# A change to a kernel

A Trainium2 kernel in Tile. Each change is traced through the code before it is run; then its result is given, and at the end why.

## The inputs

From the reference program:

~~~python
kernel_name = 'mk_gps_d2_gnn_r32_340c74'
~~~

The reference program's inputs, by name, type and shape:

~~~text
x: float32 [3125, 256]
src: int32 [50000]
dst: int32 [50000]
edge_attr_2: float32 [50000, 2]
edge_weight: float32 [50000]
L0_gnn_weight: float32 [256, 256]
L0_gnn_bias: float32 [256]
L0_mix_t: float32 [4]
L0_mix_w_qkv: float32 [256, 384]
L0_mix_mem_kv: float32 [2, 4, 32, 4]
L0_mix_w_out: float32 [128, 256]
L0_mix_b_out: float32 [256]
L0_mix_g_out: float32 [256]
L0_mix_g_pre: float32 [256]
L0_ffn_Wr: float32 [256, 8]
L0_ffn_W1s: float32 [256, 1024]
L0_ffn_b1s: float32 [1024]
L0_ffn_W2s: float32 [1024, 256]
L0_ffn_b2s: float32 [256]
L0_ffn_W1p: float32 [8, 256, 1024]
L0_ffn_b1p: float32 [8, 1024]
L0_ffn_W2p: float32 [8, 1024, 256]
L0_ffn_b2p: float32 [8, 256]
L1_gnn_W_forward: float32 [64, 256]
L1_gnn_W_reverse: float32 [64, 256]
L1_gnn_attn_forward: float32 [1, 4, 64]
L1_mix_Wqkv: float32 [1536, 256]
L1_mix_Wout: float32 [256, 512]
L1_mix_bout: float32 [256]
L1_ffn_W_gat: float32 [256, 16]
L1_ffn_att_src: float32 [4, 4]
L1_ffn_att_dst: float32 [4, 4]
L1_ffn_b_gat: float32 [16]
L1_ffn_ln_gamma: float32 [16]
L1_ffn_ln_beta: float32 [16]
L1_ffn_W1: float32 [4, 256, 512]
L1_ffn_b1: float32 [4, 512]
L1_ffn_W2: float32 [4, 512, 256]
L1_ffn_b2: float32 [4, 256]
L1_ffn_edge_index: int32 [2, 32768]
~~~

## The kernel

This version passes the check below. Parts that the changes do not touch are left out, as marked.

~~~python
from contextlib import ExitStack
import concourse.bass as bass
import concourse.tile as tile
from concourse import mybir
from concourse.masks import make_identity
from concourse._compat import with_exitstack
F32 = mybir.dt.float32
I32 = mybir.dt.int32
AF = mybir.ActivationFunctionType
OP = mybir.AluOpType
AX = mybir.AxisListType
PSUM = bass.MemoryType.PSUM
DRAM = bass.MemoryType.DRAM
N = 3125
D = 256
P = 125
NT = 25
CHUNKS = ((0, 4), (4, 4), (8, 4), (12, 4), (16, 3), (19, 3), (22, 3))
E = 50000
NJ = 391
LAST = E - 127 * NJ
GROUP = 8
TABLES = 4
LN_EPS = 1e-5
BIG = 1e30
def gather(nc, out, table, idx):
    nc.gpsimd.indirect_dma_start(
        out=out, out_offset=None, in_=table,
        in_offset=bass.IndirectOffsetOnAxis(ap=idx, axis=0))
def scatter(nc, table, idx, rows, add=False):
    kw = {"compute_op": OP.add} if add else {}
    nc.gpsimd.indirect_dma_start(
        out=table, out_offset=bass.IndirectOffsetOnAxis(ap=idx, axis=0),
        in_=rows, in_offset=None, **kw)
def row_bcast(ap, parts):
    return bass.AP(tensor=ap.tensor, offset=ap.offset, ap=[[0, parts], [1, ap.size()]])
def rows_of(table):
    return table.rearrange("(p t) d -> p t d", p=P)
class Kernel:
    def __init__(self, ctx, tc, a, out):
        self.tc, self.nc, self.a, self.out = tc, tc.nc, a, out
        self.const = ctx.enter_context(tc.tile_pool(name="const", bufs=1))
        self.dram = ctx.enter_context(tc.tile_pool(name="dram", bufs=1, space=DRAM))
    def constants(self):
        nc, a, c = self.nc, self.a, self.const
        self.x = c.tile([P, NT, D], F32, name="x")
        for t0, n in CHUNKS:
            nc.sync.dma_start(self.x[:, t0:t0 + n, :], rows_of(a["x"])[:, t0:t0 + n, :])
        self.ident = c.tile([128, 128], F32, name="ident")
        make_identity(nc, self.ident)
        self.below = c.tile([128, 128], F32, name="below")
        nc.gpsimd.memset(self.below, 1.0)
        nc.gpsimd.affine_select(out=self.below, in_=self.below, compare_op=OP.is_gt, fill=0.0,
                                base=0, pattern=[[-1, 128]], channel_multiplier=1)
        self.spare = c.tile([128, 1], F32, name="spare")
        nc.gpsimd.iota(self.spare, pattern=[[0, 1]], base=N, channel_multiplier=1,
                       allow_small_or_imprecise_dtypes=True)
        self.eps = c.tile([128, 1], F32, name="eps")
        nc.vector.memset(self.eps, LN_EPS)
        self.ones = c.tile([128, 1], F32, name="ones")
        nc.vector.memset(self.ones, 1.0)
        names = (("L0_ffn_b1s", 8), ("L0_ffn_b1p", 64), ("L1_ffn_b1", 16), ("L0_mix_g_pre", 2))
        total = sum(n for _, n in names)
        self.cols = c.tile([128, total], F32, name="cols")
        self.col_at = {}
        with self.tc.tile_pool(name="c_s", bufs=1) as sp, \
                self.tc.tile_pool(name="c_p", bufs=1, space=PSUM) as pp:
            st = sp.tile([total, 128], F32, name="c_st")
            r = 0
            for name, n in names:
                v = a[name]
                flat = bass.AP(tensor=v.tensor, offset=v.offset, ap=[[128, n], [1, 128]])
                nc.sync.dma_start(st[r:r + n, :], flat)
                self.col_at[name] = r
                r += n
            pt = pp.tile([128, total], F32, name="c_pt")
            nc.tensor.transpose(pt, st, self.ident[:total, :total])
            nc.vector.tensor_copy(self.cols, pt)
    def col(self, name, i):
        j = self.col_at[name] + i
        return self.cols[:, j:j + 1]
    def bcast(self, pool, name, parts=P):
        v = self.a[name]
        t = pool.tile([parts, v.size()], F32, name="b_" + name)
        self.nc.sync.dma_start(t, row_bcast(v, parts))
        return t
    def layernorm(self, pool, psum, tag, xT, xn=None):
        nc = self.nc
        st = pool.tile([P, NT, 6], F32, name="ln_st" + tag)
        mv = pool.tile([P, NT, 2], F32, name="ln_mv" + tag)
        rs = pool.tile([P, NT], F32, name="ln_rs" + tag)
        for t0, n in CHUNKS:
            s = slice(t0, t0 + n)
            for t in range(t0, t0 + n):
                nc.vector.bn_stats(st[:, t, :], self.x[:, t, :])
                nc.vector.bn_aggr(mv[:, t, :], st[:, t, :])
            nc.scalar.activation(rs[:, s], mv[:, s, 1], AF.Sqrt, bias=self.eps[:P])
            nc.vector.reciprocal(rs[:, s], rs[:, s])
            if xn is not None:
                row = xn[:, s, :]
            else:
                row = pool.tile([P, 4, D], F32, name="ln_row" + tag, bufs=2)
            for i in range(n):
                t = t0 + i
                nc.vector.tensor_scalar(row[:, i, :], self.x[:, t, :], mv[:, t, 0:1], rs[:, t:t + 1],
                                        op0=OP.subtract, op1=OP.mult)
            for k in range(2):
                pt = psum.tile([128, 4, P], F32, name="ln_pt")
                for i in range(n):
                    nc.tensor.transpose(pt[:, i, :], row[:, i, k * 128:(k + 1) * 128],
                                        self.ident[:P, :P])
                nc.scalar.copy(xT[:, k, t0 * P:(t0 + n) * P],
                               pt[:, :n, :].rearrange("p a b -> p (a b)"))
    def token_matmul(self, out, xT, t, w):
        for k in range(2):
            self.nc.tensor.matmul(out, xT[:, k, t * P:(t + 1) * P], w[:, k, :],
                                  start=(k == 0), stop=(k == 1))
    def edge_column(self, pool, ap, dtype, name, width=1):
        nc = self.nc
        t = pool.tile([128, NJ, width], dtype, name=name)
        nc.vector.memset(t, 0)
        head = bass.AP(tensor=ap.tensor, offset=ap.offset, ap=[[NJ * width, 127], [1, NJ * width]])
        tail = bass.AP(tensor=ap.tensor, offset=ap.offset + 127 * NJ * width,
                       ap=[[LAST * width, 1], [1, LAST * width]])
        nc.sync.dma_start(t[:127].rearrange("p j w -> p (j w)"), head)
        nc.sync.dma_start(t[127:128, :LAST, :].rearrange("p j w -> p (j w)"), tail)
        return t if width > 1 else t.rearrange("p j w -> p (j w)")
    def same_target(self, pool, psum, ps_name, idx_f, j0, n, weight=None, room=GROUP):
        nc = self.nc
        S = pool.tile([128, room, 128], F32, name="S", bufs=2)
        cnt = pool.tile([128, room], F32, name="cnt", bufs=2)
        for i0 in range(0, n, 4):
            m = min(4, n - i0)
            pt = psum.tile([128, 4, 128], F32, name=ps_name)
# ... lines 135 to 137 left out
            for i in range(m):
# ... lines 139 to 145 left out
                junk = pool.tile([128, 128], F32, name="junk", bufs=2)
# ... lines 147 to 150 left out
        off = pool.tile([128, room], F32, name="off", bufs=2)
        nc.vector.scalar_tensor_tensor(off[:, :n], idx_f[:, j0:j0 + n], self.spare, cnt[:, :n],
                                       op0=OP.subtract, op1=OP.mult)
        target = pool.tile([128, room], I32, name="target", bufs=3)
        nc.vector.tensor_sub(target[:, :n], idx_f[:, j0:j0 + n], off[:, :n])
        return S, target
    def layer0_mix(self):
        nc, tc, a = self.nc, self.tc, self.a
        with ExitStack() as c:
            big = c.enter_context(tc.tile_pool(name="l0", bufs=1))
            ed = c.enter_context(tc.tile_pool(name="l0e", bufs=1))
            ps_t = c.enter_context(tc.tile_pool(name="l0pt", bufs=2, space=PSUM))
            ps_m = c.enter_context(tc.tile_pool(name="l0pm", bufs=2, space=PSUM))
            ps_a = c.enter_context(tc.tile_pool(name="l0pa", bufs=2, space=PSUM))
            ps_c = c.enter_context(tc.tile_pool(name="l0pc", bufs=1, space=PSUM))
            wg = big.tile([128, 2, D], F32, name="wg")
# ... lines 167 to 170 left out
            wqkv = big.tile([128, 2, 384], F32, name="wqkv")
            nc.sync.dma_start(wqkv, a["L0_mix_w_qkv"].rearrange("(k p) m -> p k m", p=128))
            wout = big.tile([128, D], F32, name="wout")
            nc.sync.dma_start(wout, a["L0_mix_w_out"])
            mem = big.tile([128, 2, 4], F32, name="mem")
# ... lines 176 to 180 left out
            ymix = big.tile([P, NT, D], F32, name="ymix")
            nc.vector.memset(ymix, 0.0)
            zrow = big.tile([128, D], F32, name="zrow")
            nc.vector.memset(zrow, 0.0)
            tabs = []
            for k in range(TABLES):
                tab = self.dram.tile([N + 128, D], F32, name=f"acc0_{k}")
# ... lines 188 to 190 left out
            xn = big.tile([P, NT, D], F32, name="xn")
            xT = big.tile([128, 2, N], F32, name="xT0")
            self.layernorm(big, ps_a, "0", xT, xn)
            sup = self.dram.tile([N, D], F32, name="support")
            for t0, n in CHUNKS:
                st = ed.tile([P, 4, D], F32, name="sup_st", bufs=2)
                for i in range(n):
                    pm = ps_a.tile([P, D], F32, name="ln_pt")
# ... lines 199 to 201 left out
            src_f = ed.tile([128, NJ], F32, name="e_srcf")
            nc.vector.tensor_copy(src_f, src)
            def edges(j0):
                n = min(GROUP, NJ - j0)
                S, target = self.same_target(ed, ps_t, "ptgt", src_f, j0, n, wgt)
                for i in range(n):
                    j = j0 + i
                    g = ed.tile([128, D], F32, name="msg", bufs=6)
                    gather(nc, g, sup[:], dst[:, j:j + 1])
                    pm = ps_m.tile([128, D], F32, name="pmsg")
                    nc.tensor.matmul(pm, S[:, i, :], g, start=True, stop=True)
                    v = ed.tile([128, D], F32, name="summed", bufs=6)
                    nc.scalar.copy(v, pm)
                    scatter(nc, tabs[j % TABLES][:], target[:, i:i + 1], v, add=True)
# ... lines 216 to 221 left out
            qkv = big.tile([P, NT, 384], F32, name="qkv")
            for t in range(NT):
                pm = ps_a.tile([P, 384], F32, name="ln_pt")
# ... lines 225 to 227 left out
            kmx = big.tile([P, 128], F32, name="kmx")
            nc.vector.tensor_reduce(kmx, k_.rearrange("p t d -> p d t"), AX.X, OP.max)
            pt = ps_a.tile([128, P], F32, name="ln_pt")
            nc.tensor.transpose(pt, kmx, self.ident[:P, :P])
            kcol = big.tile([128, 2], F32, name="kcol")
            nc.vector.tensor_reduce(kcol[:, 0:1], pt, AX.X, OP.max)
            nc.vector.tensor_reduce(kcol[:, 1:2], mem[:, 0, :], AX.X, OP.max)
            kmax = big.tile([128, 2], F32, name="kmax")
            nc.vector.tensor_tensor(kmax[:, 0:1], kcol[:, 0:1], kcol[:, 1:2], OP.max)
            nc.vector.tensor_scalar(kmax[:, 1:2], kmax[:, 0:1], -1.0, None, op0=OP.mult)
            pt = ps_a.tile([P, 128], F32, name="ln_pt")
            nc.tensor.transpose(pt, kmax[:, 0:1].to_broadcast([128, P]), self.ident)
            kb = big.tile([P, 128], F32, name="kb")
# ... lines 241 to 243 left out
            kv_mem = big.tile([128, 2, 4], F32, name="kv_mem")
            nc.scalar.activation(kv_mem[:, 0, :], mem[:, 0, :], AF.Exp, bias=kmax[:, 1:2])
            nc.vector.tensor_copy(kv_mem[:, 1, :], mem[:, 1, :])
            memT = big.tile([4, 2, 128], F32, name="memT")
            for i in range(2):
                pt = ps_a.tile([4, 128], F32, name="ln_pt")
# ... lines 250 to 252 left out
            qs = big.tile([P, NT, 4], F32, name="qs")
# ... lines 254 to 256 left out
            qz = big.tile([P, NT, 4], F32, name="qz")
# ... lines 258 to 260 left out
            pc = ps_c.tile([128, 128], F32, name="pctx")
            pd = ps_c.tile([128, 1], F32, name="pden")
# ... lines 263 to 267 left out
            ctxT = big.tile([128, 128], F32, name="ctxT")
# ... lines 269 to 272 left out
            den = big.tile([128, 1], F32, name="den")
            nc.vector.reciprocal(den, pd)
            pm = ps_a.tile([128, D], F32, name="ln_pt")
            nc.tensor.matmul(pm, ctxT, wout, start=True, stop=True)
            cw = big.tile([128, D], F32, name="cw")
            nc.vector.tensor_scalar(cw, pm, den, 32.0 ** -0.5, op0=OP.mult, op1=OP.mult)
            for t0, n in CHUNKS:
                pt = ps_a.tile([128, 4, P], F32, name="ln_pt")
                for i in range(n):
                    nc.tensor.transpose(pt[:, i, :], q[:, t0 + i, :], self.ident[:P, :P])
                qT = ed.tile([128, 4, P], F32, name="qT", bufs=2)
                nc.scalar.copy(qT[:, :n, :], pt[:, :n, :])
                for i in range(n):
                    pm = ps_a.tile([P, D], F32, name="ln_pt")
# ... lines 287 to 295 left out
            for t0, n in CHUNKS:
                s = slice(t0, t0 + n)
                for tab in tabs:
                    r = ed.tile([P, 4, D], F32, name="sup_st", bufs=2)
                    nc.sync.dma_start(r[:, :n, :], rows_of(tab[:N])[:, s, :])
                    nc.vector.tensor_add(self.x[:, s, :], self.x[:, s, :], r[:, :n, :])
    def inverse_norm(self, pool, work, x, tag):
        nc = self.nc
        r = pool.tile([P, NT], F32, name="rn" + tag)
        for t in range(NT):
            sq = work.tile([P, D], F32, name="sq", bufs=2)
            nc.scalar.activation(sq, x[:, t, :], AF.Square, accum_out=r[:, t:t + 1])
        nc.scalar.activation(r, r, AF.Sqrt)
        nc.vector.tensor_scalar(r, r, 1e-12, None, op0=OP.max)
        nc.vector.reciprocal(r, r)
        nc.vector.tensor_scalar(r, r, float(D) ** 0.5, None, op0=OP.mult)
        return r
    def top_two(self, pool, v, ne, tag):
        nc = self.nc
        tie = pool.tile([P, ne, ne], F32, name="tie" + tag)
        nc.gpsimd.memset(tie, 1.0)
        nc.gpsimd.affine_select(out=tie, in_=tie, compare_op=OP.is_gt, fill=0.0, base=0,
                                pattern=[[1, ne], [-1, ne]], channel_multiplier=0)
        mask = pool.tile([P, NT, ne], F32, name="mask" + tag)
        rank = pool.tile([P, NT, ne], F32, name="rank" + tag)
        for t0 in range(0, NT, 5):
            s = slice(t0, t0 + 5)
            shape = [P, 5, ne, ne]
            gt = pool.tile(shape, F32, name="gt" + tag)
            eq = pool.tile(shape, F32, name="eq" + tag)
# ... lines 326 to 332 left out
        nc.vector.tensor_scalar(mask, rank, 2.0, None, op0=OP.is_lt)
        return mask
    def softmax_parts(self, pool, v, ne, tag):
        nc = self.nc
        mx = pool.tile([P, NT], F32, name="sm_mx" + tag)
        nc.vector.tensor_reduce(mx, v, AX.X, OP.max)
        ex = pool.tile([P, NT, ne], F32, name="sm_ex" + tag)
        nc.vector.tensor_sub(ex, v, mx[:, :, None].to_broadcast([P, NT, ne]))
        nc.scalar.activation(ex, ex, AF.Exp)
        return ex
    def normalise(self, pool, v, ne, tag):
        nc = self.nc
        z = pool.tile([P, NT], F32, name="nz" + tag)
        nc.vector.tensor_reduce(z, v, AX.X, OP.add)
        nc.vector.reciprocal(z, z)
        nc.vector.tensor_mul(v, v, z[:, :, None].to_broadcast([P, NT, ne]))
    def layer0_ffn(self):
        nc, tc, a = self.nc, self.tc, self.a
        NE, FC = 8, 8
        with ExitStack() as c:
            big = c.enter_context(tc.tile_pool(name="f0", bufs=1))
            wp = c.enter_context(tc.tile_pool(name="f0w", bufs=2))
            hp = c.enter_context(tc.tile_pool(name="f0h", bufs=2))
            ps_a = c.enter_context(tc.tile_pool(name="f0pa", bufs=2, space=PSUM))
            ps_h = c.enter_context(tc.tile_pool(name="f0ph", bufs=3, space=PSUM))
            ps_y = c.enter_context(tc.tile_pool(name="f0py", bufs=3, space=PSUM))
            wr = big.tile([128, 2, NE], F32, name="wr")
            nc.sync.dma_start(wr, a["L0_ffn_Wr"].rearrange("(k p) e -> p k e", p=128))
            b2 = big.tile([NE + 1, D], F32, name="b2")
            nc.sync.dma_start(b2[:NE, :], a["L0_ffn_b2p"])
            nc.sync.dma_start(b2[NE:, :], a["L0_ffn_b2s"][None, :])
            def weights(e):
                w1 = wp.tile([128, 2, FC * 128], F32, name="w1")
                w2 = wp.tile([128, FC, D], F32, name="w2")
                s1, s2 = (a["L0_ffn_W1s"], a["L0_ffn_W2s"]) if e < 0 else \
                    (a["L0_ffn_W1p"][e], a["L0_ffn_W2p"][e])
                nc.sync.dma_start(w1, s1.rearrange("(k p) f -> p k f", p=128))
                nc.sync.dma_start(w2, s2.rearrange("(c p) m -> p c m", p=128))
                return w1, w2
            xT = big.tile([128, 2, N], F32, name="xT1")
            with tc.tile_pool(name="f0l", bufs=1) as lp:
                self.layernorm(lp, ps_a, "1", xT)
            lg = big.tile([P, NT, NE], F32, name="lg")
            pl = ps_a.tile([P, NT, NE], F32, name="ln_pt")
# ... lines 377 to 382 left out
            gate = big.tile([P, NT, NE + 1], F32, name="gate")
# ... lines 384 to 387 left out
            gT = big.tile([NE + 1, N], F32, name="gT")
            for t0, n in CHUNKS:
                pt = ps_a.tile([NE + 1, 4, P], F32, name="ln_pt")
# ... lines 391 to 394 left out
            def hidden(e, w1, t0, n):
                h = hp.tile([128, FC, 4 * P], F32, name="h")
                for f in range(FC):
                    ph = ps_h.tile([128, 4 * P], F32, name="ph")
                    for k in range(2):
                        nc.tensor.matmul(ph[:, :n * P], w1[:, k, f * 128:(f + 1) * 128],
                                         xT[:, k, t0 * P:(t0 + n) * P], start=(k == 0), stop=(k == 1))
                    b = self.col("L0_ffn_b1s", f) if e < 0 else self.col("L0_ffn_b1p", e * FC + f)
                    nc.scalar.activation(h[:, f, :n * P], ph[:, :n * P], AF.Gelu, bias=b)
                return h
            def output(e, w2, t0, n, h):
                for i in range(n):
                    t = t0 + i
                    py = ps_y.tile([P, D], F32, name="py")
                    if e < 0:
                        nc.tensor.matmul(py, gT[:, t * P:(t + 1) * P], b2, start=True, stop=False)
                    for f in range(FC):
                        nc.tensor.matmul(py, h[:, f, i * P:(i + 1) * P], w2[:, f, :],
                                         start=(e >= 0 and f == 0), stop=(f == FC - 1))
                    if e < 0:
                        nc.vector.tensor_add(self.x[:, t, :], self.x[:, t, :], py)
                    else:
                        nc.vector.scalar_tensor_tensor(self.x[:, t, :], py, gate[:, t, e:e + 1],
                                                       self.x[:, t, :], op0=OP.mult, op1=OP.add)
            pending = None
            for e in range(-1, NE):
                w1, w2 = weights(e)
                for t0, n in CHUNKS:
                    h = hidden(e, w1, t0, n)
                    if pending is not None:
                        output(*pending)
                    pending = (e, w2, t0, n, h)
            output(*pending)
    def layer1_mix(self):
        nc, tc, a = self.nc, self.tc, self.a
        W, HD = 68, 64
        half = 25 * GROUP
        with ExitStack() as c:
            ed = c.enter_context(tc.tile_pool(name="l1e", bufs=1))
# ... lines 434 to 436 left out
            dst_f = ed.tile([128, NJ], F32, name="e_dstf")
            nc.vector.tensor_copy(dst_f, dst)
            ex = ed.tile([128, NJ, 4], F32, name="e_ex")
            msgs = [ed.tile([128, half, W], F32, name="msgs0"), None]
            tab1 = self.dram.tile([N, 2 * W], F32, name="tab1")
            tabs = [self.dram.tile([N + 128, 260], F32, name=f"acc1_{k}") for k in range(TABLES)]
            gp = c.enter_context(tc.tile_pool(name="l1g", bufs=2))
            def collect(j0, j1):
                m0 = 0 if j0 < half else half
                mt = msgs[0] if j0 < half else msgs[1]
                for j in range(j0, j1, GROUP):
                    n = min(GROUP, j1 - j)
                    g = gp.tile([128, GROUP, 2 * W], F32, name="g1")
# ... lines 450 to 457 left out
            with ExitStack() as m:
                big = m.enter_context(tc.tile_pool(name="l1", bufs=1))
                wk = m.enter_context(tc.tile_pool(name="l1w", bufs=2))
                ps_a = m.enter_context(tc.tile_pool(name="l1pa", bufs=2, space=PSUM))
                ps_k = m.enter_context(tc.tile_pool(name="l1pk", bufs=4, space=PSUM))
                ps_c = m.enter_context(tc.tile_pool(name="l1pc", bufs=1, space=PSUM))
                wcat = big.tile([128, 2, 2 * W], F32, name="wcat")
                attn = big.tile([4, HD], F32, name="attn")
                nc.sync.dma_start(attn, a["L1_gnn_attn_forward"][0])
                attnT = big.tile([HD, 4], F32, name="attnT")
                pt = ps_a.tile([HD, 4], F32, name="ln_pt")
                nc.tensor.transpose(pt, attn, self.ident[:4, :4])
                nc.vector.tensor_copy(attnT, pt)
                for i, name in enumerate(("L1_gnn_W_forward", "L1_gnn_W_reverse")):
                    w = wk.tile([HD, D], F32, name="w_nat")
                    nc.sync.dma_start(w, a[name])
                    for k in range(2):
                        wk_ = w[:, k * 128:(k + 1) * 128]
                        pt = ps_a.tile([128, HD], F32, name="ln_pt")
                        nc.tensor.transpose(pt, wk_, self.ident[:HD, :HD])
                        nc.vector.tensor_copy(wcat[:, k, i * W:i * W + HD], pt)
                        pt = ps_a.tile([128, 4], F32, name="ln_pt")
                        nc.tensor.matmul(pt, wk_, attnT, start=True, stop=True)
                        nc.vector.tensor_copy(wcat[:, k, i * W + HD:(i + 1) * W], pt)
                xT = big.tile([128, 2, N], F32, name="xT2")
                with tc.tile_pool(name="l1l", bufs=1) as lp:
                    self.layernorm(lp, ps_a, "2", xT)
                for t0, n in CHUNKS:
                    st = wk.tile([P, 4, 2 * W], F32, name="t1_st")
                    for i in range(n):
                        pm = ps_a.tile([P, 2 * W], F32, name="ln_pt")
# ... lines 489 to 491 left out
                zero = wk.tile([128, 260], F32, name="zero", bufs=1)
# ... lines 493 to 498 left out
            gb = c.enter_context(tc.tile_pool(name="l1b", bufs=1))
            msgs[1] = gb.tile([128, NJ - half, W], F32, name="msgs1")
            collect(half, NJ)
            ps_t = c.enter_context(tc.tile_pool(name="l1pt", bufs=2, space=PSUM))
            ps_m = c.enter_context(tc.tile_pool(name="l1pm", bufs=3, space=PSUM))
            ps_s = c.enter_context(tc.tile_pool(name="l1ps", bufs=1, space=PSUM))
# ... lines 505 to 507 left out
            real = ed.tile([128, NJ], F32, name="e_real")
# ... lines 509 to 512 left out
            mx = ed.tile([128, 4], F32, name="e_mx")
            nc.vector.tensor_reduce(mx, ex.rearrange("p j h -> p h j"), AX.X, OP.max)
            pt = ps_s.tile([4, 128], F32, name="psm")
            nc.tensor.transpose(pt, mx, self.ident)
            top = ed.tile([4, 1], F32, name="e_top")
            nc.vector.tensor_reduce(top, pt, AX.X, OP.max)
            pt = ps_s.tile([128, 4], F32, name="psm")
# ... lines 520 to 523 left out
            for j0 in range(0, NJ, GROUP):
                n = min(GROUP, NJ - j0)
                S, target = self.same_target(gb, ps_t, "ptgt", dst_f, j0, n)
                for i in range(n):
                    j = j0 + i
                    mt, jm = (msgs[0], j) if j < half else (msgs[1], j - half)
                    v = gb.tile([128, 260], F32, name="v1", bufs=4)
# ... lines 531 to 534 left out
                    pm = ps_m.tile([128, 260], F32, name="pmsg")
                    nc.tensor.matmul(pm, S[:, i, :], v, start=True, stop=True)
                    o = gb.tile([128, 260], F32, name="summed", bufs=6)
                    nc.scalar.copy(o, pm)
                    scatter(nc, tabs[j % TABLES][:], target[:, i:i + 1], o, add=True)
            for t0, n in CHUNKS:
                s = slice(t0, t0 + n)
                acc = None
                for tab in tabs:
                    r = gb.tile([P, 4, 260], F32, name="r1", bufs=4)
# ... lines 545 to 549 left out
                den = gb.tile([P, 4, 4], F32, name="den1", bufs=2)
# ... lines 551 to 555 left out
    def galerkin(self, big, wk, ps_a, ps_k, ps_c, xT):
        nc, a = self.nc, self.a
        wkv = big.tile([128, 2, 1024], F32, name="wkv")
        for c4 in range(2):
            nat = wk.tile([128, 4, D], F32, name="nat4", bufs=1)
            nc.sync.dma_start(nat, a["L1_mix_Wqkv"][512 + 512 * c4:1024 + 512 * c4, :]
                              .rearrange("(c p) d -> p c d", p=128))
            for k in range(2):
                pt = ps_a.tile([128, 4, 128], F32, name="ln_pt")
# ... lines 565 to 568 left out
        pc = ps_c.tile([128, 4, 128], F32, name="pdots")
        for t in range(NT):
            kv = wk.tile([P, 16, 64], F32, name="kv")
            for i in range(2):
                pk = ps_k.tile([P, 512], F32, name="pk")
                self.token_matmul(pk, xT, t, wkv[:, :, 512 * i:512 * i + 512])
                nc.scalar.copy(kv[:, 8 * i:8 * i + 8, :].rearrange("p a b -> p (a b)"), pk)
            mu = wk.tile([P, 16], F32, name="kv_mu")
# ... lines 577 to 579 left out
            sq = wk.tile([P, 16, 64], F32, name="kv_sq", bufs=1)
            nc.scalar.activation(sq, kv, AF.Square)
            var = wk.tile([P, 16], F32, name="kv_var")
# ... lines 583 to 585 left out
            both = wk.tile([P, 8], F32, name="kv_both")
# ... lines 587 to 594 left out
        dots = big.tile([128, 4, 128], F32, name="dots")
# ... lines 596 to 598 left out
        woT = big.tile([128, 4, D], F32, name="woT")
        nat = wk.tile([128, 2, 512], F32, name="nat4", bufs=1)
        nc.sync.dma_start(nat, a["L1_mix_Wout"].rearrange("(c p) f -> p c f", p=128))
        for cc in range(2):
            pt = ps_a.tile([128, 4, 128], F32, name="ln_pt")
# ... lines 604 to 606 left out
        m2 = big.tile([128, 4, D], F32, name="m2")
        for hp in range(4):
            pm = ps_a.tile([128, D], F32, name="ln_pt")
            nc.tensor.matmul(pm, dots[:, hp, :], woT[:, hp, :], start=True, stop=True)
            nc.vector.tensor_scalar(m2[:, hp, :], pm, 1.0 / N, None, op0=OP.mult)
        wq = wk.tile([128, 4, D], F32, name="nat4", bufs=1)
        nc.sync.dma_start(wq, a["L1_mix_Wqkv"][0:512, :].rearrange("(c p) d -> p c d", p=128))
        g = big.tile([128, 2, D], F32, name="gm")
        for k in range(2):
            pm = ps_a.tile([128, D], F32, name="ln_pt")
# ... lines 617 to 622 left out
        for t in range(NT):
            pm = ps_k.tile([P, D], F32, name="pk")
            self.token_matmul(pm, xT, t, g)
            nc.vector.tensor_add(self.x[:, t, :], self.x[:, t, :], pm)
    def layer1_ffn(self):
        nc, tc, a = self.nc, self.tc, self.a
        NE, FC = 4, 4
        NJ2 = 256
        KT, SETS = 4, 3
        R = 32
        with ExitStack() as c:
            big = c.enter_context(tc.tile_pool(name="f1", bufs=1))
            ps_a = c.enter_context(tc.tile_pool(name="f1pa", bufs=2, space=PSUM))
            ps_h = c.enter_context(tc.tile_pool(name="f1ph", bufs=2, space=PSUM))
            ps_y = c.enter_context(tc.tile_pool(name="f1py", bufs=2, space=PSUM))
            ps_e = c.enter_context(tc.tile_pool(name="f1pe", bufs=2, space=PSUM))
            es = big.tile([128, NJ2], I32, name="g_src")
            nc.sync.dma_start(es, a["L1_ffn_edge_index"][0].rearrange("(p j) -> p j", p=128))
            edi = big.tile([128, NJ2], I32, name="g_dst")
            nc.sync.dma_start(edi, a["L1_ffn_edge_index"][1].rearrange("(p j) -> p j", p=128))
            ef = big.tile([128, NJ2], F32, name="g_dstf")
            nc.vector.tensor_copy(ef, edi)
            wgat = big.tile([128, 2, 16], F32, name="wgat")
# ... lines 646 to 648 left out
            xT = big.tile([128, 2, N], F32, name="xT3")
            with tc.tile_pool(name="f1l", bufs=1) as lp:
                self.layernorm(lp, ps_a, "3", xT)
                srow = lp.tile([P, NT, 20], F32, name="srow")
                ph = ps_a.tile([P, NT, 16], F32, name="ln_pt")
# ... lines 654 to 657 left out
                prod = lp.tile([P, NT, 16], F32, name="prod")
                row = lp.tile([P, NT, R], F32, name="row0")
# ... lines 660 to 663 left out
                tabg = self.dram.tile([N, 20], F32, name="tabg")
# ... lines 665 to 669 left out
                tabs = [self.dram.tile([N + 128, R], F32, name=f"accg{k}") for k in range(KT * SETS)]
                for tab in tabs[1:]:
                    nc.sync.dma_start(rows_of(tab[:N]), row)
                row1 = lp.tile([P, NT, R], F32, name="row1")
# ... lines 674 to 677 left out
            yp = c.enter_context(tc.tile_pool(name="f1y", bufs=1))
            y = yp.tile([P, NE, NT, D], F32, name="y")
            work = c.enter_context(ExitStack())
            wk = work.enter_context(tc.tile_pool(name="f1w", bufs=2))
            ga = work.enter_context(tc.tile_pool(name="f1g", bufs=2))
            steps = NJ2 // KT
            def fetch(g):
                gs = ga.tile([128, KT, 20], F32, name="gs", bufs=4)
                gd = ga.tile([128, KT, R], F32, name="gd", bufs=4)
                for k in range(KT):
                    j = g * KT + k
                    gather(nc, gs[:, k, :], tabg[:], es[:, j:j + 1])
                for k in range(KT):
                    j = g * KT + k
                    gather(nc, gd[:, k, :], tabs[(g % SETS) * KT + k][:N], edi[:, j:j + 1])
                return gs, gd
            def fold(g, gs, gd):
                S, target = self.same_target(ga, ps_e, "ge", ef, g * KT, KT, room=KT)
                pen = ga.tile([128, KT, 128], F32, name="gpen")
                nc.scalar.activation(pen, S, AF.Copy, scale=BIG, bias=-BIG)
                e = ga.tile([128, KT, 4], F32, name="g_e")
                nc.vector.tensor_add(e, gs[:, :, 16:20], gd[:, :, 24:28])
                nc.vector.scalar_tensor_tensor(e, e, 0.2, e, op0=OP.mult, op1=OP.max)
                m = ga.tile([128, KT, 4], F32, name="g_m")
                for k in range(KT):
                    pe = ps_e.tile([128, 4, 128], F32, name="ge")
# ... lines 704 to 706 left out
                    tmp = ga.tile([128, 4, 128], F32, name="gtmp")
# ... lines 708 to 710 left out
                x8 = ga.tile([128, KT, 8], F32, name="g_x8")
# ... lines 712 to 714 left out
                v = ga.tile([128, KT, 20], F32, name="g_v")
# ... lines 716 to 720 left out
                pv = ps_a.tile([128, KT, 20], F32, name="ln_pt")
# ... lines 722 to 735 left out
            def weights(ei):
                w1 = wk.tile([128, 2, FC * 128], F32, name="fw1")
                nc.sync.dma_start(w1, a["L1_ffn_W1"][ei].rearrange("(k p) f -> p k f", p=128))
                w2 = wk.tile([128, FC, D], F32, name="fw2")
                nc.sync.dma_start(w2, a["L1_ffn_W2"][ei].rearrange("(c p) m -> p c m", p=128))
                b2 = wk.tile([P, D], F32, name="fb2")
                nc.sync.dma_start(b2, row_bcast(a["L1_ffn_b2"][ei], P))
                return w1, w2, b2
            def expert(ei, t0, n):
# ... lines 745 to 747 left out
                hs = wk.tile([128, FC, 4 * P], F32, name="fh")
                for f in range(FC):
                    ph = ps_h.tile([128, 4 * P], F32, name="fph")
# ... lines 751 to 755 left out
                for i in range(n):
                    py = ps_y.tile([P, D], F32, name="fpy")
# ... lines 758 to 771 left out
            ga = c.enter_context(tc.tile_pool(name="f1m", bufs=2))
            agg = big.tile([P, NT, 16], F32, name="agg")
            nt = KT * SETS
            for t0 in range(0, NT, 5):
                s = slice(t0, t0 + 5)
                tr = ga.tile([P, nt, 5, R], F32, name="tr", bufs=1)
                for k, tab in enumerate(tabs):
                    nc.sync.dma_start(tr[:, k, :, :], rows_of(tab[:N])[:, s, :])
                m = ga.tile([P, 5, 4], F32, name="tr_m")
                nc.vector.tensor_reduce(m, tr[:, :, :, 0:4].rearrange("p k t h -> p t h k"), AX.X, OP.max)
                cor = ga.tile([P, nt, 5, 4], F32, name="tr_c")
# ... lines 783 to 788 left out
                tot = ga.tile([P, 5, 20], F32, name="tr_t")
# ... lines 790 to 795 left out
            def all_tiles(v):
                return v[:, None, :].to_broadcast([P, NT, 16])
            nc.vector.tensor_add(agg, agg, all_tiles(vec["b_gat"]))
            mu = ga.tile([P, NT], F32, name="s_mu", bufs=1)
# ... lines 800 to 802 left out
            sq = ga.tile([P, NT, 16], F32, name="s_sq", bufs=1)
# ... lines 804 to 810 left out
            sc = ga.tile([P, NT, NE], F32, name="s_sc", bufs=1)
            nc.vector.tensor_reduce(sc, agg.rearrange("p t (h e) -> p t e h", h=4), AX.X, OP.add)
            nc.vector.tensor_scalar(sc, sc, 0.25, None, op0=OP.mult)
            with tc.tile_pool(name="f1s", bufs=1) as sp:
# ... lines 815 to 826 left out
def kernel_body(ctx: ExitStack, tc: tile.TileContext, a, out):
    k = Kernel(ctx, tc, a, out)
    k.constants()
    k.layer0_mix()
    k.layer0_ffn()
    k.layer1_mix()
    k.layer1_ffn()
_INS = [
# ... lines 835 to 842 left out
def kernel(**inputs):
# ... lines 844 to 850 left out
    for name in _INS:
        a = _np.ascontiguousarray(inputs[name])
        arrays[f"in_{name}_dram"] = a
        args[name] = nc.dram_tensor(f"in_{name}_dram", a.shape, _mybir.dt.from_np(a.dtype),
                                    kind="ExternalInput").ap()
    out = nc.dram_tensor("out_0_dram", (N, D), F32, kind="ExternalOutput").ap()
# ... lines 857 to 861 left out
~~~

## The check

Each version is built for the chip and then run in the instruction-level simulator with its race detector on. The run must end, and the outputs must be finite and agree with the reference within bounds. A version can fail by a data race, a semaphore race, a deadlock, NaN or inf, wrong values, a read of memory that it has not written, or a refusal by the build. The simulator fills memory that was never written with NaN and refuses most reads of bytes that still belong to an earlier tile. Tile gives a tile its slot at its first write; tiles of one tag take their slots in the order in which the code first writes them, while other ready work may be reordered; a deadlock over slots is found when the kernel is built.

## Change 1, to the kernel above

~~~diff
--- before.py
+++ after.py
@@ -21,6 +21,10 @@
 LAST = E - 127 * NJ
 GROUP = 8
 TABLES = 4
+BLK = 256
+NBLK = 2 * N // BLK + 8
+SLOTS = NBLK * BLK
+SW = 264
 LN_EPS = 1e-5
 BIG = 1e30
 def gather(nc, out, table, idx):
@@ -29,7 +33,7 @@
         in_offset=bass.IndirectOffsetOnAxis(ap=idx, axis=0))
 def scatter(nc, table, idx, rows, add=False):
     kw = {"compute_op": OP.add} if add else {}
-    nc.gpsimd.indirect_dma_start(
+    return nc.gpsimd.indirect_dma_start(
         out=table, out_offset=bass.IndirectOffsetOnAxis(ap=idx, axis=0),
         in_=rows, in_offset=None, **kw)
 def row_bcast(ap, parts):
@@ -346,12 +350,29 @@
         nc.vector.tensor_reduce(z, v, AX.X, OP.add)
         nc.vector.reciprocal(z, z)
         nc.vector.tensor_mul(v, v, z[:, :, None].to_broadcast([P, NT, ne]))
+    def unordered(self, group, ins):
+        self.tc.declare_no_dep(ins.ins, group=group, reason="rows of their own")
+        self.tc.add_to_no_dep_group(group, ins.ins)
+    def prepare_slots(self):
+        nc = self.nc
+        self.slots = self.dram.tile([SLOTS, SW], F32, name="slots")
+        self.y2 = self.dram.tile([2 * N + SLOTS, D], F32, name="y2")
+        with self.tc.tile_pool(name="ps", bufs=1) as sp:
+            e = sp.tile([128, SW], F32, name="empty")
+            nc.vector.memset(e, 0.0)
+            nc.vector.memset(e[:, 258:260], -1.0)
+            nc.sync.dma_start(self.slots[:].rearrange("(b p) w -> p b w", p=128),
+                              e[:, None, :].to_broadcast([128, SLOTS // 128, SW]))
+            self.b1p = self.dram.tile([8, 128, 8], F32, name="b1p")
+            c0 = self.col_at["L0_ffn_b1p"]
+            nc.sync.dma_start(self.b1p[:].rearrange("e p f -> p e f"),
+                              self.cols[:, c0:c0 + 64].rearrange("p (e f) -> p e f", e=8))
     def layer0_ffn(self):
         nc, tc, a = self.nc, self.tc, self.a
         NE, FC = 8, 8
         with ExitStack() as c:
             big = c.enter_context(tc.tile_pool(name="f0", bufs=1))
-            wp = c.enter_context(tc.tile_pool(name="f0w", bufs=2))
+            wp = c.enter_context(tc.tile_pool(name="f0w", bufs=3))
             hp = c.enter_context(tc.tile_pool(name="f0h", bufs=2))
             ps_a = c.enter_context(tc.tile_pool(name="f0pa", bufs=2, space=PSUM))
             ps_h = c.enter_context(tc.tile_pool(name="f0ph", bufs=3, space=PSUM))
@@ -361,17 +382,20 @@
             b2 = big.tile([NE + 1, D], F32, name="b2")
             nc.sync.dma_start(b2[:NE, :], a["L0_ffn_b2p"])
             nc.sync.dma_start(b2[NE:, :], a["L0_ffn_b2s"][None, :])
-            def weights(e):
-                w1 = wp.tile([128, 2, FC * 128], F32, name="w1")
-                w2 = wp.tile([128, FC, D], F32, name="w2")
-                s1, s2 = (a["L0_ffn_W1s"], a["L0_ffn_W2s"]) if e < 0 else \
-                    (a["L0_ffn_W1p"][e], a["L0_ffn_W2p"][e])
-                nc.sync.dma_start(w1, s1.rearrange("(k p) f -> p k f", p=128))
-                nc.sync.dma_start(w2, s2.rearrange("(c p) m -> p c m", p=128))
-                return w1, w2
+            w1s = wp.tile([128, 2, FC * 128], F32, name="w1")
+            w2s = wp.tile([128, FC, D], F32, name="w2")
+            nc.sync.dma_start(w1s, a["L0_ffn_W1s"].rearrange("(k p) f -> p k f", p=128))
+            nc.sync.dma_start(w2s, a["L0_ffn_W2s"].rearrange("(c p) m -> p c m", p=128))
             xT = big.tile([128, 2, N], F32, name="xT1")
-            with tc.tile_pool(name="f0l", bufs=1) as lp:
-                self.layernorm(lp, ps_a, "1", xT)
+            rows = big.tile([P, NT, SW], F32, name="rows")
+            nc.vector.memset(rows[:, :, 261:SW], 0.0)
+            self.layernorm(big, ps_a, "1", xT, rows[:, :, 0:D])
+            above = big.tile([128, 128], F32, name="above")
+            nc.gpsimd.memset(above, 1.0)
+            nc.gpsimd.affine_select(out=above, in_=above, compare_op=OP.is_gt, fill=0.0, base=0,
+                                    pattern=[[1, 128]], channel_multiplier=-1)
+            full = big.tile([128, 128], F32, name="full")
+            nc.vector.memset(full, 1.0)
             lg = big.tile([P, NT, NE], F32, name="lg")
             pl = ps_a.tile([P, NT, NE], F32, name="ln_pt")
             for t in range(NT):
@@ -385,6 +409,63 @@
             g8 = gate[:, :, :NE]
             nc.vector.tensor_mul(g8, rw, mask)
             self.normalise(big, g8, NE, "g")
+            pre = ps_h.tile([P, NT, NE], F32, name="ph")
+            tot = ps_h.tile([P, NT, NE], F32, name="ph")
+            flat = mask.rearrange("p t e -> p (t e)")
+            nc.tensor.matmul(pre.rearrange("p t e -> p (t e)"), above[:P, :P], flat,
+                             start=True, stop=True)
+            nc.tensor.matmul(tot.rearrange("p t e -> p (t e)"), full[:P, :P], flat,
+                             start=True, stop=True)
+            cnt = big.tile([P, NE, NT], F32, name="cnt")
+            nc.vector.tensor_copy(cnt, tot.rearrange("p t e -> p e t"))
+            run = big.tile([P, NE, NT], F32, name="run")
+            zero = big.tile([P, NT], F32, name="zero")
+            nc.vector.memset(zero, 0.0)
+            for e in range(NE):
+                nc.vector.tensor_tensor_scan(run[:, e, :], cnt[:, e, :], zero, 0.0, OP.add, OP.add)
+            nbi = big.tile([P, NE], I32, name="nbi")
+            nb = big.tile([P, NE], F32, name="nb")
+            nc.vector.tensor_scalar(nb, run[:, :, NT - 1], float(BLK - 1), None, op0=OP.add)
+            nc.vector.tensor_copy(nbi, nb)
+            nc.vector.tensor_scalar(nbi, nbi, BLK.bit_length() - 1, None, op0=OP.logical_shift_right)
+            nc.vector.tensor_copy(nb, nbi)
+            end = big.tile([P, NE], F32, name="end")
+            nc.vector.tensor_tensor_scan(end, nb, zero[:, :NE], 0.0, OP.add, OP.add)
+            first = big.tile([P, NE], F32, name="first")
+            nc.vector.tensor_sub(first, end, nb)
+            which = big.tile([1, NBLK, NE], F32, name="which")
+            nc.gpsimd.iota(which, pattern=[[1, NBLK], [0, NE]], base=0, channel_multiplier=0,
+                           allow_small_or_imprecise_dtypes=True)
+            nc.vector.tensor_tensor(which, which, first[:1, None, :].to_broadcast([1, NBLK, NE]), OP.is_ge)
+            exf = big.tile([1, NBLK], F32, name="exf")
+            nc.vector.tensor_reduce(exf, which[:, :, 1:], AX.X, OP.add)
+            exi = big.tile([1, NBLK], I32, name="exi")
+            nc.vector.tensor_copy(exi, exf)
+            nc.vector.tensor_sub(run, run, cnt)
+            nc.vector.scalar_tensor_tensor(run, first[:, :, None].to_broadcast([P, NE, NT]), float(BLK), run,
+                                           op0=OP.mult, op1=OP.add)
+            val = big.tile([P, NT, NE], F32, name="val")
+            nc.vector.scalar_tensor_tensor(val, pre, 1.0, run.rearrange("p e t -> p t e"),
+                                           op0=OP.add, op1=OP.add)
+            nc.vector.tensor_mul(val, val, mask)
+            ab = big.tile([P, 2, NT], F32, name="ab")
+            nc.vector.tensor_reduce(ab[:, 0, :], val, AX.X, OP.max)
+            nc.vector.tensor_reduce(ab[:, 1, :], val, AX.X, OP.add)
+            nc.vector.tensor_sub(ab[:, 1, :], ab[:, 1, :], ab[:, 0, :])
+            for i in range(2):
+                sel = big.tile([P, NT, NE], F32, name="sel", bufs=2)
+                nc.vector.tensor_tensor(sel, val, ab[:, i, :, None].to_broadcast([P, NT, NE]), OP.is_equal)
+                nc.vector.tensor_mul(sel, sel, g8)
+                nc.vector.tensor_reduce(rows[:, :, D + i], sel, AX.X, OP.add)
+            nc.vector.tensor_scalar(ab, ab, 1.0, None, op0=OP.subtract)
+            nc.vector.tensor_copy(rows[:, :, D + 2:D + 4].rearrange("p t i -> p i t"), ab)
+            nc.gpsimd.iota(rows[:, :, D + 4:D + 5], pattern=[[1, NT], [0, 1]], base=0, channel_multiplier=NT,
+                           allow_small_or_imprecise_dtypes=True)
+            abi = big.tile([P, 2, NT], I32, name="abi")
+            nc.vector.tensor_copy(abi, ab)
+            for t in range(NT):
+                for i in range(2):
+                    self.unordered("slots", scatter(nc, self.slots[:], abi[:, i, t:t + 1], rows[:, t, :]))
             gT = big.tile([NE + 1, N], F32, name="gT")
             for t0, n in CHUNKS:
                 pt = ps_a.tile([NE + 1, 4, P], F32, name="ln_pt")
@@ -392,39 +473,103 @@
                     nc.tensor.transpose(pt[:, i, :], gate[:, t0 + i, :], self.ident[:P, :P])
                 nc.vector.tensor_copy(gT[:, t0 * P:(t0 + n) * P],
                                       pt[:, :n, :].rearrange("p a b -> p (a b)"))
-            def hidden(e, w1, t0, n):
+            def hidden(t0, n):
                 h = hp.tile([128, FC, 4 * P], F32, name="h")
                 for f in range(FC):
                     ph = ps_h.tile([128, 4 * P], F32, name="ph")
                     for k in range(2):
-                        nc.tensor.matmul(ph[:, :n * P], w1[:, k, f * 128:(f + 1) * 128],
+                        nc.tensor.matmul(ph[:, :n * P], w1s[:, k, f * 128:(f + 1) * 128],
                                          xT[:, k, t0 * P:(t0 + n) * P], start=(k == 0), stop=(k == 1))
-                    b = self.col("L0_ffn_b1s", f) if e < 0 else self.col("L0_ffn_b1p", e * FC + f)
-                    nc.scalar.activation(h[:, f, :n * P], ph[:, :n * P], AF.Gelu, bias=b)
-                return h
-            def output(e, w2, t0, n, h):
+                    nc.scalar.activation(h[:, f, :n * P], ph[:, :n * P], AF.Gelu,
+                                         bias=self.col("L0_ffn_b1s", f))
+                return t0, n, h
+            def output(t0, n, h):
                 for i in range(n):
                     t = t0 + i
                     py = ps_y.tile([P, D], F32, name="py")
-                    if e < 0:
-                        nc.tensor.matmul(py, gT[:, t * P:(t + 1) * P], b2, start=True, stop=False)
                     for f in range(FC):
-                        nc.tensor.matmul(py, h[:, f, i * P:(i + 1) * P], w2[:, f, :],
-                                         start=(e >= 0 and f == 0), stop=(f == FC - 1))
-                    if e < 0:
-                        nc.vector.tensor_add(self.x[:, t, :], self.x[:, t, :], py)
-                    else:
-                        nc.vector.scalar_tensor_tensor(self.x[:, t, :], py, gate[:, t, e:e + 1],
-                                                       self.x[:, t, :], op0=OP.mult, op1=OP.add)
+                        nc.tensor.matmul(py, h[:, f, i * P:(i + 1) * P], w2s[:, f, :],
+                                         start=(f == 0), stop=False)
+                    nc.tensor.matmul(py, gT[:, t * P:(t + 1) * P], b2, start=False, stop=True)
+                    nc.vector.tensor_add(self.x[:, t, :], self.x[:, t, :], py)
             pending = None
-            for e in range(-1, NE):
-                w1, w2 = weights(e)
-                for t0, n in CHUNKS:
-                    h = hidden(e, w1, t0, n)
-                    if pending is not None:
-                        output(*pending)
-                    pending = (e, w2, t0, n, h)
-            output(*pending)
+            for t0, n in CHUNKS:
+                nxt = hidden(t0, n)
+                if pending is not None:
+                    output(*pending)
+                pending = nxt
+            base = big.tile([128, BLK // 128], F32, name="slot_no")
+            nc.gpsimd.iota(base, pattern=[[128, BLK // 128]], base=0, channel_multiplier=1,
+                           allow_small_or_imprecise_dtypes=True)
+            SB = BLK // 128
+            def block_in(b):
+                e = nc.sync.value_load(exi[0:1, b:b + 1], min_val=0, max_val=NE - 1)
+                w1 = wp.tile([128, 2, FC * 128], F32, name="w1")
+                w2 = wp.tile([128, FC, D], F32, name="w2")
+                b1 = wp.tile([128, FC], F32, name="b1")
+                rw_ = wp.tile([128, SB, SW], F32, name="srow")
+                nc.sync.dma_start(rw_, self.slots[b * BLK:(b + 1) * BLK, :].rearrange("(i p) w -> p i w", p=128))
+                nc.sync.dma_start(w1, a["L0_ffn_W1p"][bass.ds(e, 1)].rearrange("o (k p) f -> p (o k) f", p=128))
+                nc.sync.dma_start(w2, a["L0_ffn_W2p"][bass.ds(e, 1)].rearrange("o (c p) m -> p (o c) m", p=128))
+                nc.sync.dma_start(b1, self.b1p[bass.ds(e, 1)].rearrange("o p f -> p (o f)"))
+                return w1, w2, b1, rw_
+            def block_hidden(b, w1, w2, b1, r):
+                xs = hp.tile([128, 2, BLK], F32, name="xs")
+                pt = ps_a.tile([128, 2, SB, 128], F32, name="ln_pt")
+                for k in range(2):
+                    for i in range(SB):
+                        nc.tensor.transpose(pt[:, k, i, :], r[:, i, k * 128:(k + 1) * 128], self.ident)
+                nc.vector.tensor_copy(xs, pt.rearrange("p k i b -> p k (i b)"))
+                h = hp.tile([128, FC, BLK], F32, name="h")
+                for f in range(FC):
+                    ph = ps_h.tile([128, BLK], F32, name="ph")
+                    for k in range(2):
+                        nc.tensor.matmul(ph, w1[:, k, f * 128:(f + 1) * 128], xs[:, k, :],
+                                         start=(k == 0), stop=(k == 1))
+                    nc.scalar.activation(h[:, f, :], ph, AF.Gelu, bias=b1[:, f:f + 1])
+                own = hp.tile([128, SB, 4], F32, name="own")
+                at, mine = own[:, :, 3], own[:, :, 0:2]
+                nc.vector.tensor_scalar(at, base, float(b * BLK), None, op0=OP.add)
+                nc.vector.tensor_tensor(mine, r[:, :, D + 2:D + 4],
+                                        at[:, :, None].to_broadcast([128, SB, 2]), OP.is_equal)
+                gt = hp.tile([128, SB, 2], F32, name="gt")
+                nc.vector.tensor_mul(gt, mine, r[:, :, D:D + 2])
+                nc.vector.tensor_reduce(own[:, :, 2], gt, AX.X, OP.add)
+                to = hp.tile([128, SB, 2], F32, name="to")
+                nc.vector.scalar_tensor_tensor(to[:, :, 0], r[:, :, D + 4], -2.0 * N, at,
+                                               op0=OP.add, op1=OP.subtract)
+                nc.vector.tensor_scalar(to[:, :, 1], to[:, :, 0], float(N), None, op0=OP.add)
+                nc.vector.tensor_mul(to, to, mine)
+                nc.vector.tensor_reduce(own[:, :, 0], to, AX.X, OP.add)
+                toi = hp.tile([128, SB], I32, name="toi")
+                nc.vector.scalar_tensor_tensor(toi, at, 2.0 * N, own[:, :, 0], op0=OP.add, op1=OP.add)
+                to = toi
+                return w2, h, own, to
+            def block_out(w2, h, own, to):
+                for i in range(SB):
+                    py = ps_y.tile([128, D], F32, name="py")
+                    for f in range(FC):
+                        nc.tensor.matmul(py, h[:, f, i * 128:(i + 1) * 128], w2[:, f, :],
+                                         start=(f == 0), stop=(f == FC - 1))
+                    yo = hp.tile([128, D], F32, name="yo", bufs=4)
+                    nc.vector.tensor_scalar(yo, py, own[:, i, 2:3], None, op0=OP.mult)
+                    self.unordered("y2", scatter(nc, self.y2[:], to[:, i:i + 1], yo))
+            todo = None
+            for b in range(NBLK):
+                ins = block_in(b)
+                nxt = block_hidden(b, *ins)
+                if b == 0:
+                    output(*pending)
+                else:
+                    block_out(*todo)
+                todo = nxt
+            block_out(*todo)
+            for t0, n in CHUNKS:
+                s = slice(t0, t0 + n)
+                for i in range(2):
+                    r = hp.tile([P, 4, D], F32, name="yr", bufs=2)
+                    nc.sync.dma_start(r[:, :n, :], rows_of(self.y2[i * N:(i + 1) * N])[:, s, :])
+                    nc.vector.tensor_add(self.x[:, s, :], self.x[:, s, :], r[:, :n, :])
     def layer1_mix(self):
         nc, tc, a = self.nc, self.tc, self.a
         W, HD = 68, 64
@@ -827,6 +972,7 @@
 def kernel_body(ctx: ExitStack, tc: tile.TileContext, a, out):
     k = Kernel(ctx, tc, a, out)
     k.constants()
+    k.prepare_slots()
     k.layer0_mix()
     k.layer0_ffn()
     k.layer1_mix()
~~~

### Trace

1. Hunks in order.
- Constants: BLK=256, NBLK=6250//256+8=32, SLOTS=8192, SW=264.
- `scatter` returns its instruction.
- `unordered` drops dependencies within a group; `prepare_slots` adds DRAM `slots` [8192,264], `y2` [14442,256], `b1p` [8,128,8].
- `f0w` goes to `bufs=3`.
- `w1s`, `w2s` take tags w1, w2; `layernorm` writes `rows[:, :, 0:D]` in `big`; `above`, `full` added.
- Routing: `pre`, `tot` (tag ph), scans, `exi`, `ab`, 50 scatters into `slots`.
- `hidden`/`output` serve the shared expert; 32 blocks with register-indexed weights, 64 scatters into `y2`, final adds.
- `kernel_body` calls `prepare_slots`.

2. Left out: lines 377-387 (`rw`, `mask`, `gate[:, :, NE]`), the ranking in `top_two`, and the bodies of `declare_no_dep`, `add_to_no_dep_group`, `value_load`.

3. Slot numbers. `above` keeps 1 where j-p>0, so `above[k,m]`=1 for k<m and `pre[m]` counts chosen tokens on lower partitions of tile t. `tot` is the tile total on all 125 partitions. The scan with `zero` is an inclusive running sum; `run-cnt` makes it exclusive. Example: expert totals 800, 700 give `nb`=(800+255)>>8=4 and (700+255)>>8=3, `first`=0, 4; expert 1 holds slots 1024..1723, blocks 4 to 6. Can blocks exceed 32? `rank < 2` gives 6250 choices; the sum of ceilings is at most (6250+8·255)//256=32, so the largest slot is 8191. All values are integers below 2^24.

4. `exf` counts experts 1..7 with b ≥ `first[e]`: b=3 gives 0, b=4 gives 1, b=31 at most 7, inside `max_val=NE - 1`. An empty expert shares `first` with its successor and is skipped. Unused trailing blocks get 7 and hold only empty rows.

5. Is every column of `rows` written before the scatter? 0:256 by `layernorm`, 256:258 by `tensor_reduce(rows[:, :, D + i], ...)`, 258:260 by the copy of `ab`, 260 by the iota (p·25+t, the row order of `rows_of`), 261:264 by the memset. `val` is slot+1 ≥ 1 where chosen and 0 elsewhere, so max and sum-max are the two choices and `is_equal` picks one gate each; `sel` is built before `ab` loses 1. Complete.

6. Block indices. `"(i p) w -> p i w"` puts slot b·256+i·128+p at `r[p,i]`; `base`=128i+p, so `at` equals it. For b=0, i=0, p=3, token 40 with second slot 3: `mine`=(0,1), `to[1]`=40-6250-3+3125, `toi`=3+6250-3088=3165=N+40. First choices land on row tok. An empty row carries -1 in 258:260, `mine`=(0,0), `toi`=2N+`at`, at most 14441 for b=31, the last row of `y2`. `own[:, :, 0]` is overwritten only after `tensor_mul(to, to, mine)`. Empty rows are zeros with gate 0, so `yo` is finite. The final loop reads `y2[0:2N]`, each row written once; the unwritten tail is never read.

7. Arithmetic. `gT·b2` is still added once, now last with `start=False` on the columns that f=0 opened with `start=True`. Expert terms are gate·(h·W2) as before. `b1p[e,p,f]` = `cols[p, c0+8e+f]`, equal to the old `col("L0_ffn_b1p", e * FC + f)`; `cols` is written in `constants`, which runs first.

8. Races in the unordered groups. Do two scatters of a group share bytes? Step 3 gives each choice its own slot, step 6 each slot its own `y2` row, so no row is named twice, within one DMA or across DMAs. The Trainium skill, "DMA: Bandwidth & Descriptors", states that DMAs on one queue are not ordered and that only a completion wait orders them, so queue order gives nothing here. The fill in `prepare_slots`, the `rw_` loads and the `yr` loads are never passed to `unordered`; only scatter-to-scatter edges are declared away. How Tile carries the fill→scatter and scatter→load edges over a whole group is not printed and stays an open point.

9. Slot cycles. Tag h (2 slots): last chunk's h, then block 0's; `output(*pending)` at b=0 frees the first for block 1; block 2 needs block 0's, freed by `block_out` at b=1, earlier in the code. `own`, `toi` follow the same pattern down to b=31. Tag w2 (3): `w2s`, block 0, block 1; block 2 waits on `output(*pending)`, already traced. Tag ph (3): `pre` is released by `val`, `tot` by `cnt`, neither depending on a later ph. No cycle forms.

10. PSUM and operands. Banks: 2+3+3=8. `pt` [128,2,2,128] is 2048 B, one bank; `pre` is 800 B; `ph` [128,256] 1024 B. The Trainium skill, "PSUM — Partial Sum Buffer", allows packed transposes in one bank since none accumulates, and one PSUM tensor input per VectorE instruction: `val` has only `pre`, `yo` only `py`. GpSimd touches SBUF only. All two-input VectorE operands start at partition 0. `e` is loaded on `nc.sync` and used only by `nc.sync` DMAs, none of which casts. The shift runs on I32 to I32.

11. SBUF per partition, each tile rounded to 32 B.
- const: 25600+1024+96+384=27104.
- `big`: wr, b2 1088; xT 25024; rows 26400; layernorm 960; above, full 1024; lg 800; softmax 928; top_two 4416; gate 928; two `nz` 256; cnt, run 1600; zero 128; nbi..first 128; which 1024; exf, exi 256; val 800; ab, abi 448; sel 1600; gT 12512; base 32: 80352.
- `f0w`: 3·(8192+8192+32+2112)=55584.
- `f0h`: h 32000, xs 4096, four small tags 256, yo 4096, yr 8192: 48640.
Total 211680. The Trainium skill, "SBUF — State Buffer", gives about 208 KiB usable, 212992 B, and calls it approximate. The printed tiles fit with about 1300 B over.

12. Removed code. `weights` and the `f0l` pool go; no explicit wait leaves with them. `self.x` is read by `layernorm` before any add writes it, an edge Tile tracks on the tile.

13. Weighing. No printed line forces a fault. Possible ones, by order met: a refusal for SBUF space or for the 32 register loads at build (step 11 closes the first narrowly), then a race around the unordered groups (step 8). The riskiest new access is the unordered scatter into `y2`; it is closed by `scalar_tensor_tensor(toi, at, 2.0 * N, own[:, :, 0], ...)`, which gives every slot, filled or empty, a row of its own. The version is expected to pass.

Verdict before the run: it passes the check (chance of passing: 57 in 100).

### Result

The version passed the check.

## Why change 1 passed

A near version failed with a data race:

~~~text
RaceCondition: Single-core race (core 0)
WRITE(y2_100) without proper synchronization with prior op WRITE(y2_100) that updates DMASW6_49 to 1680, but this WRITE only waited on DMASW6_49 >= 1664. Both are SDMA packets (numbered per (queue, engine) ring, over the whole run, in the order their producers registered them): prior is packet #838 on SWDGE queue 0 (qPoolDynamic) engine 0; current is packet #839 on SWDGE queue 0 (qPoolDynamic) engine 0: same ring (engine 0), but no packet from #838 up to (not including) #839 carries DMB or WB, and a bit on the later packet itself orders nothing before it. Remedy: DMB or WB on the earlier packe [cut]
[cut]
~~~

From that version to this one (the hunks that bear on the fault; one other is left out):

~~~diff
--- before.py
+++ after.py
@@ -357,10 +357,9 @@
         nc = self.nc
         self.slots = self.dram.tile([SLOTS, SW], F32, name="slots")
-        self.y2 = self.dram.tile([2 * N + 128, D], F32, name="y2")
+        self.y2 = self.dram.tile([2 * N + SLOTS, D], F32, name="y2")
         with self.tc.tile_pool(name="ps", bufs=1) as sp:
             e = sp.tile([128, SW], F32, name="empty")
             nc.vector.memset(e, 0.0)
             nc.vector.memset(e[:, 258:260], -1.0)
-            nc.vector.tensor_copy(e[:, 260:261], self.spare)
             nc.sync.dma_start(self.slots[:].rearrange("(b p) w -> p b w", p=128),
                               e[:, None, :].to_broadcast([128, SLOTS // 128, SW]))
@@ -530,13 +529,20 @@
                     nc.scalar.activation(h[:, f, :], ph, AF.Gelu, bias=b1[:, f:f + 1])
                 own = hp.tile([128, SB, 4], F32, name="own")
-                nc.vector.scalar_tensor_tensor(own[:, :, 0], base, float(b * BLK), r[:, :, D + 2],
-                                               op0=OP.add, op1=OP.is_equal)
-                nc.vector.tensor_sub(own[:, :, 1], r[:, :, D], r[:, :, D + 1])
-                nc.vector.tensor_mul(own[:, :, 1], own[:, :, 1], own[:, :, 0])
-                nc.vector.tensor_add(own[:, :, 1], own[:, :, 1], r[:, :, D + 1])
-                nc.vector.scalar_tensor_tensor(own[:, :, 2], own[:, :, 0], -float(N), r[:, :, D + 4],
-                                               op0=OP.mult, op1=OP.add)
-                to = hp.tile([128, SB], I32, name="to")
-                nc.vector.tensor_scalar(to, own[:, :, 2], float(N), None, op0=OP.add)
+                at, mine = own[:, :, 3], own[:, :, 0:2]
+                nc.vector.tensor_scalar(at, base, float(b * BLK), None, op0=OP.add)
+                nc.vector.tensor_tensor(mine, r[:, :, D + 2:D + 4],
+                                        at[:, :, None].to_broadcast([128, SB, 2]), OP.is_equal)
+                gt = hp.tile([128, SB, 2], F32, name="gt")
+                nc.vector.tensor_mul(gt, mine, r[:, :, D:D + 2])
+                nc.vector.tensor_reduce(own[:, :, 2], gt, AX.X, OP.add)
+                to = hp.tile([128, SB, 2], F32, name="to")
+                nc.vector.scalar_tensor_tensor(to[:, :, 0], r[:, :, D + 4], -2.0 * N, at,
+                                               op0=OP.add, op1=OP.subtract)
+                nc.vector.tensor_scalar(to[:, :, 1], to[:, :, 0], float(N), None, op0=OP.add)
+                nc.vector.tensor_mul(to, to, mine)
+                nc.vector.tensor_reduce(own[:, :, 0], to, AX.X, OP.add)
+                toi = hp.tile([128, SB], I32, name="toi")
+                nc.vector.scalar_tensor_tensor(toi, at, 2.0 * N, own[:, :, 0], op0=OP.add, op1=OP.add)
+                to = toi
                 return w2, h, own, to
             def block_out(w2, h, own, to):
~~~

The weakest place is the group of 64 scatters into `y2`. The code sets the rule: `self.unordered("y2", ...)` removes the edges between them with the reason "rows of their own", so no two may name one row. The Trainium skill, "DMA: Bandwidth & Descriptors", states that a later descriptor on one queue of one engine does not guarantee the earlier write has finished; the message agrees ("same ring (engine 0)", no DMB or WB).

The near version filled column 260 of every empty slot with `self.spare` (N+p). With `own[:, :, 0]` equal to 0, `to` became 2N+p, one of 128 rows of `y2` `[2 * N + 128, D]`. There are 8192-6250=1942 empty slots, so those rows were written many times. The message names two writes of `y2_100`, packets #838 and #839, the later waiting on 1664 where 1680 was needed; they are likely consecutive scatters with an empty slot on the same partition.

Here `tensor_mul(to, to, mine)` zeroes the offset of an empty slot, and `scalar_tensor_tensor(toi, at, 2.0 * N, own[:, :, 0], ...)` sends it to row 2N+`at`, its own, at most 14441, inside `[2 * N + SLOTS, D]`. The shared `spare` rows of the older accumulating scatters never pass through `unordered`, so Tile keeps their edges. The chip was not run.

The trace in hindsight. Steps 6 and 8 decided it: each slot, filled or empty, gets its own `y2` row. The items that step 11 lists for `big` sum to 80352 as stated, and its total of 211680 stands. Step 11's "two `nz` 256" and step 3's "`rank < 2` gives 6250 choices" rested on left-out lines. The result settles, for the build and the simulator, the SBUF fit, the 32 register loads and the fill→scatter and scatter→load edges left open in step 8.

To carry over. When a change declares a group of indirect scatters free of dependencies, compute the destination index for padding and empty entries as well as real ones, and check that each gets a row no other scatter of the group names and that the table is sized for it.
